# A change to a kernel

A Trainium2 kernel in Tile for eight cores. Each change is traced through the code before it is run; then its result is given, and at the end why.

## The inputs

From the reference program:

~~~python
kernel_name = 'mk_seq_postln_d1_jaxref_r4_8599d7'
~~~

The reference program's inputs, by name, type and shape, before any split over the cores:

~~~text
L0_attn_x: bfloat16 [8, 1024, 256]
L0_attn_wq: bfloat16 [256, 64]
L0_attn_bq: bfloat16 [64]
L0_attn_wk: bfloat16 [256, 64]
L0_attn_bk: bfloat16 [64]
L0_attn_wv: bfloat16 [256, 64]
L0_attn_bv: bfloat16 [64]
L0_attn_wo: bfloat16 [64, 256]
L0_attn_bo: bfloat16 [256]
L0_ffn_wqkv: bfloat16 [2, 256, 1536]
L0_ffn_q_scale: bfloat16 [2, 64]
L0_ffn_k_scale: bfloat16 [2, 64]
L0_ffn_wo: bfloat16 [2, 512, 256]
L0_ffn_ln_g: bfloat16 [2, 256]
L0_ffn_ln_b: bfloat16 [2, 256]
L0_ffn_w1: bfloat16 [2, 256, 1364]
L0_ffn_b1: bfloat16 [2, 1364]
L0_ffn_w2: bfloat16 [2, 682, 256]
L0_ffn_b2: bfloat16 [2, 256]
~~~

## The kernel

This version passes the check below.

~~~python
import ml_dtypes
import numpy as np
from concourse import mybir
DT = mybir.dt
BF = DT.bfloat16
F32 = DT.float32
AF = mybir.ActivationFunctionType
ALU = mybir.AluOpType
T = 1024
E = 256
CH = [384, 384, 256]
NCH = len(CH)
T0 = [sum(CH[:c]) for c in range(NCH)]
C = max(CH)
NT = C // 128
HID = 682
HT = 6
NEG = -1e30
LNEXP = "natural_log_exp_and_others"
def input_shard_spec():
    return {"L0_attn_x": (("core_a", "core_b", "hbm"), None, None)}
def _consts():
    d = np.arange(0, 64, 2, dtype=np.float64)
    inv = 1.0 / 10000.0 ** (d / 64)
    t = np.arange(T, dtype=np.float64)
    fr = (t[:, None].astype(np.float32) * inv[None, :].astype(np.float32)).astype(np.float64)
    base = (d + 0.4 * 64) / (1.4 * 64)
    power = (t - T // 2) / 64.0
    sc = base[None, :] ** power[:, None]
    cos, sin = np.cos(fr), np.sin(fr)
    tabs = [cos * sc, sin * sc, cos / sc, sin / sc]
    tab = np.stack([np.tile(a.T, (4, 1)) for a in tabs], axis=1)
    tab = tab.reshape(128, 4 * T)
    p = np.arange(128)
    ident = np.eye(128)
    k = p % 64
    off = np.arange(64)
    mask_l = np.where(off[None, :] >= k[:, None], 0.0, NEG)
    mask_r = np.where(off[None, :] <= k[:, None], 0.0, NEG)
    ones_d = np.zeros((128, 32))
    ones_d[:64, :16] = 1
    ones_d[64:, 16:] = 1
    ones_s = np.zeros((128, 32))
    for h in range(4):
        ones_s[32 * h : 32 * h + 32, 8 * h : 8 * h + 8] = 1
    caus = np.where(np.arange(128)[None, :] >= p[:, None], 0.0, NEG)
    shift = (p[:, None] == np.arange(128)[None, :] - 1).astype(np.float64)
    carry = np.zeros((128, 128))
    carry[127, 0] = 1
    unshift = shift.T
    uncarry = carry.T
    misc = np.concatenate(
        [ident, mask_l, mask_r, ones_d, ones_s, caus, shift, carry, unshift, uncarry], axis=1
    )
    return tab.astype(ml_dtypes.bfloat16), misc.astype(ml_dtypes.bfloat16)
def kernel(tc, ins, outs):
    nc = tc.nc
    out = outs[0]
    V, A, G, PE = nc.vector, nc.scalar, nc.gpsimd, nc.tensor
    tab_np, misc_np = _consts()
    tab_d = nc.inline_tensor(tab_np)
    misc_d = nc.inline_tensor(misc_np)
    with (
        tc.sbuf_pool(name="cst", bufs=1) as cst,
        tc.sbuf_pool(name="wrk", bufs=2) as wrk,
        tc.psum_pool(name="ps", bufs=3) as psp,
    ):
        def mm(name):
            return psp.tile([128, 512], F32, name=name, tag="mm")
        x = ins["L0_attn_x"]
        xr = x[0, :, :].rearrange("(t p) e -> p t e", p=128)
        xn = wrk.tile([128, 8, E], BF, name="xn", tag="xn", bufs=1)
        n0 = CH[0] // 128
        misc = cst.tile([128, 960], BF, name="misc")
        nc.scalar.dma_start(out=misc[:], in_=misc_d[:, :])
        nc.sync.dma_start(out=xn[:, 0:n0, :], in_=xr[:, 0:n0, :])
        ident = misc[:, 0:128]
        mask2 = misc[:, 128:256].rearrange("p (s q) -> p s q", s=2)
        ones_d = misc[:, 256:288]
        ones_s = misc[:, 288:320]
        caus = misc[:, 320:448]
        shm, crm, ush, ucr = (misc[:, 448 + 128 * i : 576 + 128 * i] for i in range(4))
        wA = cst.tile([128, 2, 128], BF, name="wA")
        wB = cst.tile([128, 2, 128], BF, name="wB")
        wq_r = ins["L0_attn_wq"][:, :].rearrange("(k p) h -> p k h", p=128)
        wk_r = ins["L0_attn_wk"][:, :].rearrange("(k p) h -> p k h", p=128)
        nc.scalar.dma_start(out=wA[:, :, 0:64], in_=wq_r)
        nc.scalar.dma_start(out=wA[:, :, 64:128], in_=wk_r)
        wv0 = cst.tile([128, 2, 64], BF, name="wv0")
        nc.scalar.dma_start(out=wv0[:], in_=ins["L0_attn_wv"][:, :].rearrange("(k p) h -> p k h", p=128))
        bqk = cst.tile([128, 2], BF, name="bqk")
        bq, bk = ins["L0_attn_bq"], ins["L0_attn_bk"]
        nc.sync.dma_start(out=bqk[0:64, 0:1], in_=bq[:].unsqueeze(1))
        nc.sync.dma_start(out=bqk[64:128, 0:1], in_=bk[:].unsqueeze(1))
        nc.sync.dma_start(out=bqk[0:64, 1:2], in_=bk[:].unsqueeze(1))
        nc.sync.dma_start(out=bqk[64:128, 1:2], in_=bq[:].unsqueeze(1))
        nc.sync.dma_start(out=xn[:, n0:8, :], in_=xr[:, n0:8, :])
        V.tensor_copy(wB[:, :, 0:64], wA[:, :, 64:128])
        V.tensor_copy(wB[:, :, 64:128], wA[:, :, 0:64])
        bqf = cst.tile([128, 2], F32, name="bqf")
        V.tensor_copy(bqf[:], bqk[:])
        woa = cst.tile([65, 257], BF, name="woa")
        V.memset(woa[0:64, 256:257], 0.0)
        V.memset(woa[64:65, 256:257], 1.0)
        nc.sync.dma_start(out=woa[0:64, 0:256], in_=ins["L0_attn_wo"][:, :])
        bvp = cst.tile([64, 65], BF, name="bvp")
        V.memset(bvp[:], 0.0)
        nc.sync.dma_start(out=bvp[:, 64:65], in_=ins["L0_attn_bv"][:].unsqueeze(1))
        bo = cst.tile([65, 256], BF, name="bo")
        nc.sync.dma_start(out=bo[64:65, :], in_=ins["L0_attn_bo"][:].unsqueeze(0))
        wqkv, wqk, w1, w2, wo = [], [], [], [], []
        tab = cst.tile([128, 4, T], BF, name="tab")
        scb = cst.tile([128, 2, 4], BF, name="scb")
        b1b = cst.tile([128, 2, 2, HT], BF, name="b1b")
        G.memset(b1b[:], 0.0)
        lnb = cst.tile([128, 2, 2, 2], BF, name="lnb")
        wst = []
        def load_qkv(l):
            a = wrk.tile([128, 2, 1024], BF, name="wst", tag="wst", bufs=1)
            wr = ins["L0_ffn_wqkv"][l].rearrange("(k p) n -> p k n", p=128)
            nc.sync.dma_start(out=a[:], in_=wr[:, :, 0:1024])
            v = cst.tile([128, 2, 512], BF, name=f"wvl{l}")
            nc.sync.dma_start(out=v[:], in_=wr[:, :, 1024:1536])
            wqkv.append(v)
            b = cst.tile([128, 2, 2, 2, 2, 128], BF, name=f"wqk{l}")
            for qk in range(2):
                for j in range(2):
                    for kh in range(2):
                        src = a[:, kh, 512 * qk + 256 * j : 512 * qk + 256 * j + 256].rearrange("p (h a d) -> p a h d", h=4, a=2)
                        G.tensor_copy(b[:, kh, qk, j].rearrange("p a (h d) -> p a h d", h=4), src)
            wqk.append(b)
        def load_ffn(l):
            a = cst.tile([128, 4, E], BF, name=f"wo{l}")
            nc.sync.dma_start(out=a[:], in_=ins["L0_ffn_wo"][l].rearrange("(k p) n -> p k n", p=128))
            wo.append(a)
            a = cst.tile([128, 2, 2 * HID], BF, name=f"w1{l}")
            nc.sync.dma_start(out=a[:], in_=ins["L0_ffn_w1"][l].rearrange("(k p) n -> p k n", p=128))
            w1.append(a)
            a = cst.tile([128, 6, E], BF, name=f"w2{l}")
            nc.sync.dma_start(out=a[:, 0:5, :], in_=ins["L0_ffn_w2"][l, 0:640].rearrange("(k p) n -> p k n", p=128))
            nc.sync.dma_start(out=a[0:42, 5, :], in_=ins["L0_ffn_w2"][l, 640:682])
            nc.sync.dma_start(out=a[42:43, 5, :], in_=ins["L0_ffn_b2"][l].unsqueeze(0))
            w2.append(a)
        load_qkv(0)
        for g in range(4):
            for qk, nm in enumerate(("L0_ffn_q_scale", "L0_ffn_k_scale")):
                nc.sync.dma_start(
                    out=scb[32 * g : 32 * g + 32, qk, :],
                    in_=ins[nm][:, :].flatten().rearrange("(g d) -> d g", d=32),
                )
        nc.sync.dma_start(out=tab[:], in_=tab_d[:, :].rearrange("p (a t) -> p a t", a=4))
        for l in range(2):
            for ag in range(2):
                o = ag * HID
                nc.sync.dma_start(
                    out=b1b[:, l, ag, 0:5],
                    in_=ins["L0_ffn_b1"][l, o : o + 640].rearrange("(i p) -> p i", p=128),
                )
                nc.sync.dma_start(
                    out=b1b[0:42, l, ag, 5:6], in_=ins["L0_ffn_b1"][l, o + 640 : o + 682].unsqueeze(1)
                )
            nc.sync.dma_start(out=lnb[:, l, 0, :], in_=ins["L0_ffn_ln_g"][l].rearrange("(k p) -> p k", p=128))
            nc.sync.dma_start(out=lnb[:, l, 1, :], in_=ins["L0_ffn_ln_b"][l].rearrange("(k p) -> p k", p=128))
        load_ffn(0)
        load_qkv(1)
        load_ffn(1)
        scf = cst.tile([128, 2, 4], F32, name="scf")
        nscf = cst.tile([128, 2, 4], F32, name="nscf")
        b1f = cst.tile([128, 2, 2, HT], F32, name="b1f")
        lnf = cst.tile([128, 2, 2, 2], F32, name="lnf")
        def small_scales():
            G.tensor_copy(scf[:], scb[:])
            G.tensor_scalar(out=nscf[:], in0=scb[:], scalar1=-1.0, scalar2=None, op0=ALU.mult)
        def small_biases():
            G.tensor_copy(b1f[:], b1b[:])
            G.tensor_copy(lnf[:], lnb[:])
        nhalf = cst.tile([128, 4], F32, name="nhalf")
        V.memset(nhalf[:], -0.5)
        lnr_b = cst.tile([128, 1], F32, name="lnr_b")
        V.memset(lnr_b[:], 0.5 * 17 * float(np.log(2.0)))
        def ln_stats(src, name):
            st = wrk.tile([128, 4, 6], F32, name="st", tag="st")
            mv = wrk.tile([128, 4, 2], F32, name="mv", tag="mv")
            rs = wrk.tile([128, 4], F32, name="rs", tag="rs")
            n = len(src)
            for i, s in enumerate(src):
                V.bn_stats(out=st[:, i, :], in_=s)
                V.bn_aggr(out=mv[:, i, :], in_=st[:, i, :])
            ve = wrk.tile([128, 4], F32, name="ve", tag="ve")
            V.tensor_scalar(out=ve[:, 0:n], in0=mv[:, 0:n, 1], scalar1=1e-5, scalar2=None, op0=ALU.add)
            G.tensor_tensor(out=rs[:, 0:n], in0=ve[:, 0:n], in1=nhalf[:, 0:n], op=ALU.pow)
            return mv, rs
        A.preload_act_table_set(LNEXP)
        X1 = [cst.tile([128, CH[c] // 128, E], BF, name=f"X1_{c}") for c in range(NCH)]
        S = [cst.tile([128, CH[c] // 128, E], BF, name=f"S_{c}") for c in range(NCH)]
        tail = cst.tile([1, NCH, 128], BF, name="tail")
        xT = wrk.tile([128, 2, T], BF, name="xT", tag="xT", bufs=1)
        qkA = cst.tile([128, T], BF, name="qkA")
        qkB = cst.tile([128, T], BF, name="qkB")
        v1 = cst.tile([128, 8, 65], BF, name="v1")
        V.memset(v1[:, :, 64:65], 1.0)
        def l0_bias():
            pb = mm("pb")
            PE.matmul(pb[0:65, 0:256], lhsT=bvp[:], rhs=woa[0:64, 0:256], start=True, stop=True)
            V.tensor_tensor(out=woa[64:65, 0:256], in0=pb[64:65, 0:256], in1=bo[64:65, :], op=ALU.add)
        def l0_proj(c):
            n, t0 = CH[c], T0[c]
            nt, i0 = n // 128, t0 // 128
            for kh in range(2):
                pt = psp.tile([128, 4, 128], BF, name="pt", tag="mm")
                for i in range(nt):
                    PE.transpose(pt[:, i, :], xn[:, i0 + i, 128 * kh : 128 * kh + 128], ident)
                V.tensor_copy(xT[:, kh, t0 : t0 + n], pt[:, 0:nt, :].rearrange("p a b -> p (a b)"))
            for w, dst, bi in ((wA, qkA, 0), (wB, qkB, 1)):
                pq = mm("pq")
                for kh in range(2):
                    PE.matmul(pq[:, 0:n], lhsT=w[:, kh, :], rhs=xT[:, kh, t0 : t0 + n], start=kh == 0, stop=kh == 1)
                A.activation(dst[:, t0 : t0 + n], pq[:, 0:n], AF.Identity, bias=bqf[:, bi : bi + 1])
            yield
            pv = mm("pv")
            for i in range(nt):
                for kh in range(2):
                    PE.matmul(
                        pv[:, 64 * i : 64 * i + 64],
                        lhsT=xT[:, kh, t0 + 128 * i : t0 + 128 * i + 128],
                        rhs=wv0[:, kh, :],
                        start=kh == 0,
                        stop=kh == 1,
                    )
            V.tensor_copy(v1[:, i0 : i0 + nt, 0:64], pv[:, 0 : 64 * nt].rearrange("p (a b) -> p a b", a=nt))
            yield
        def l0_attn(c):
            C, t0 = CH[c], T0[c]
            nt, i0 = C // 128, t0 // 128
            zp = psp.tile([128, 512], F32, name="zp", tag="o", bufs=2)
            nk = i0 + nt
            pend = None
            def av(kt, pp, n):
                PE.matmul(zp[0:65, C - n : C], lhsT=v1[:, kt, :], rhs=pp[:, 0:n], start=kt == 0, stop=kt == nk - 1)
            for kt in range(nk):
                q0 = max(128 * kt, t0)
                n = t0 + C - q0
                sp = mm("sp")
                ks = slice(128 * kt, 128 * kt + 128)
                qs = slice(q0, q0 + n)
                diag = q0 == 128 * kt
                if kt % 2 == 0:
                    PE.matmul(sp[:, 0:n], lhsT=qkB[0:64, ks], rhs=qkA[0:64, qs], start=True, stop=not diag)
                else:
                    PE.matmul(sp[:, 0:n], lhsT=qkA[64:128, ks], rhs=qkB[64:128, qs], start=True, stop=not diag)
                if diag:
                    PE.matmul(sp[:, 0:128], lhsT=ident, rhs=caus, start=False, stop=True)
                pp = wrk.tile([128, 512], BF, name="pp", tag="pp", bufs=4)
                A.activation(pp[:, 0:n], sp[:, 0:n], AF.Exp, scale=0.125)
                if pend is not None:
                    av(*pend)
                pend = (kt, pp, n)
                yield
            av(*pend)
            zs = wrk.tile([65, C], BF, name="zs", tag="zs")
            V.tensor_copy(zs[:], zp[0:65, 0:C])
            us = wrk.tile([128, NT, E], BF, name="us", tag="us", bufs=1)
            rd = wrk.tile([128, 4], F32, name="rd0", tag="rd0")
            for i in range(nt):
                yp = mm("yp")
                PE.matmul(yp[:, 0:257], lhsT=zs[:, 128 * i : 128 * i + 128], rhs=woa[:], start=True, stop=True)
                V.reciprocal(rd[:, i : i + 1], yp[:, 256:257])
                V.scalar_tensor_tensor(
                    out=us[:, i, :], in0=yp[:, 0:256], scalar=rd[:, i : i + 1], in1=xn[:, i0 + i, :],
                    op0=ALU.mult, op1=ALU.add,
                )
            yield
            mv, rs = ln_stats([us[:, i, :] for i in range(nt)], "l0")
            for i in range(nt):
                V.tensor_scalar(
                    out=X1[c][:, i, :], in0=us[:, i, :], scalar1=mv[:, i, 0:1], scalar2=rs[:, i : i + 1],
                    op0=ALU.subtract, op1=ALU.mult,
                )
            G.tensor_copy(S[c][:, :, 0:128], X1[c][:, :, 0:128])
            sh = mm("sh")
            for i in range(nt):
                k = i0 + i
                prev = X1[c][:, i - 1, 128:256] if i else (X1[c - 1][:, CH[c - 1] // 128 - 1, 128:256] if c else None)
                o = sh[:, 128 * i : 128 * i + 128]
                PE.matmul(o, lhsT=shm, rhs=X1[c][:, i, 128:256], start=True, stop=prev is None)
                if prev is not None:
                    PE.matmul(o, lhsT=crm, rhs=prev, start=False, stop=True)
            A.activation(S[c][:, :, 128:256], sh[:, 0:C].rearrange("p (a b) -> p a b", b=128), AF.Copy)
            tl = mm("tl")
            PE.matmul(tl[0:1, 0:128], lhsT=ident[:, 127:128], rhs=X1[c][:, nt - 1, 128:256], start=True, stop=True)
            V.tensor_copy(tail[:, c, :], tl[0:1, 0:128])
            yield
        def make_tabs(l, c):
            res = []
            ts = slice(T0[c], T0[c] + CH[c])
            for qk in range(2):
                ct = wrk.tile([128, 2, CH[c]], BF, name=f"ct{qk}", tag=f"ct{qk}", bufs=2)
                st = wrk.tile([128, 2, CH[c]], BF, name=f"st{qk}", tag=f"st{qk}", bufs=2)
                for h in range(2):
                    V.tensor_scalar(out=ct[:, h, :], in0=tab[:, 2 * qk, ts], scalar1=scf[:, qk, 2 * l + h : 2 * l + h + 1], scalar2=None, op0=ALU.mult)
                    sg = scf if h == 0 else nscf
                    V.tensor_scalar(out=st[:, h, :], in0=tab[:, 2 * qk + 1, ts], scalar1=sg[:, qk, 2 * l + h : 2 * l + h + 1], scalar2=None, op0=ALU.mult)
                res.append((ct, st))
            return res
        KR = [[None] * NCH for _ in range(2)]
        QR = [[None] * NCH for _ in range(2)]
        VV = [[None] * NCH for _ in range(2)]
        OT = [[None] * NCH for _ in range(2)]
        GA = [[None] * NCH for _ in range(2)]
        def transpose_in(src, dst, nt, evac):
            for kh in range(2):
                pt = psp.tile([128, 4, 128], BF, name="pt", tag="mm")
                for i in range(nt):
                    PE.transpose(pt[:, i, :], src[:, i, 128 * kh : 128 * kh + 128], ident)
                evac(dst[:, kh, :], pt[:, 0:nt, :].rearrange("p a b -> p (a b)"), kh)
        def proj(l, c):
            C = CH[c]
            hT = wrk.tile([128, 2, C], BF, name="hT", tag="hT", bufs=3)
            transpose_in(S[c], hT, C // 128, lambda o, i, kh: V.tensor_copy(o, i))
            tabs = make_tabs(l, c)
            yield
            raws = []
            ssq = mm("ssq")
            for qk in range(2):
                raw = wrk.tile([128, 2, 2, C], BF, name="raw", tag="raw", bufs=2)
                sq = wrk.tile([128, 2, 2, C], BF, name="sq", tag="sq", bufs=2)
                for j in range(2):
                    for half in range(2):
                        pq = mm("pq")
                        for kh in range(2):
                            PE.matmul(pq[:, 0:C], lhsT=wqk[l][:, kh, qk, j, half, :], rhs=hT[:, kh, :], start=kh == 0, stop=kh == 1)
                        A.activation(raw[:, j, half, :], pq[:, 0:C], AF.Copy)
                    G.tensor_tensor(out=sq[:, j], in0=raw[:, j], in1=raw[:, j], op=ALU.mult)
                    yield
                raws.append((raw, sq))
            vv = wrk.tile([128, C // 64, 256], BF, name="vv", tag="vv", bufs=3)
            for tp in range(C // 128):
                pv = mm("pv")
                for ti in range(2):
                    t = 2 * tp + ti
                    for kh in range(2):
                        for j in range(2):
                            PE.matmul(
                                pv[64 * j : 64 * j + 64, 256 * ti : 256 * ti + 256],
                                lhsT=hT[:, kh, 64 * t : 64 * t + 64],
                                rhs=wqkv[l][:, kh, 256 * j : 256 * j + 256],
                                start=kh == 0, stop=kh == 1, tile_position=(0, 64 * j),
                            )
                A.activation(vv[:, 2 * tp : 2 * tp + 2, :], pv[:].rearrange("p (a b) -> p a b", a=2), AF.Copy)
                if tp % 2 == 0:
                    yield
            VV[l][c] = vv
            for half in range(2):
                for qk in range(2):
                    for j in range(2):
                        g = 2 * qk + j
                        PE.matmul(ssq[32 * g : 32 * g + 32, 0:C], lhsT=ones_s, rhs=raws[qk][1][:, j, half, :], start=half == 0, stop=half == 1, tile_position=(0, 32 * g))
            sqc = wrk.tile([128, C], F32, name="sqc", tag="sqc", bufs=1)
            V.tensor_scalar(out=sqc[:], in0=ssq[:, 0:C], scalar1=1e-24, scalar2=None, op0=ALU.max)
            lnq = wrk.tile([128, C], F32, name="lnq", tag="lnq", bufs=1)
            A.activation(lnq[:], sqc[:], AF.Ln, scale=float(2.0**17))
            rq = wrk.tile([128, C], BF, name="rq", tag="rq")
            A.activation(rq[:], lnq[:], AF.Exp, scale=-0.5, bias=lnr_b[:])
            yield
            rbs = []
            for qk in range(2):
                rb = wrk.tile([128, 2, C], BF, name="rb", tag="rb")
                for j in range(2):
                    g = 2 * qk + j
                    src = rq[32 * g : 32 * g + 32, :].rearrange("(h r) t -> h r t", r=8)[:, 0:1, :].to_broadcast([4, 32, C])
                    nc.sync.dma_start(out=rb[:, j, :], in_=src)
                rbs.append(rb)
            for qk in range(2):
                ct, st = tabs[qk]
                raw = raws[qk][0]
                t1 = wrk.tile([128, 2, 2, C], BF, name="t1", tag="t1", bufs=1)
                t2 = wrk.tile([128, 2, 2, C], BF, name="t2", tag="t2", bufs=1)
                V.tensor_tensor(out=t1[:], in0=raw[:], in1=ct[:].unsqueeze(1).to_broadcast([128, 2, 2, C]), op=ALU.mult)
                V.tensor_tensor(out=t2[:], in0=raw[:], in1=st[:].unsqueeze(1).to_broadcast([128, 2, 2, C]), op=ALU.mult)
                V.tensor_tensor(out=t1[:, :, 0, :], in0=t1[:, :, 0, :], in1=t2[:, :, 1, :], op=ALU.add)
                V.tensor_tensor(out=t1[:, :, 1, :], in0=t1[:, :, 1, :], in1=t2[:, :, 0, :], op=ALU.add)
                fr = wrk.tile([128, 2, 2, C], BF, name=f"fr{qk}", tag=f"fr{qk}", bufs=2 + qk)
                V.tensor_tensor(out=fr[:], in0=t1[:], in1=rbs[qk][:].unsqueeze(2).to_broadcast([128, 2, 2, C]), op=ALU.mult)
                (QR if qk == 0 else KR)[l][c] = fr
                yield
        WH = {}
        for c in range(NCH):
            for i in range(CH[c] // 64):
                WH[T0[c] // 64 + i] = (c, i)
        def attend(l, c):
            C, t0 = CH[c], T0[c]
            ot = wrk.tile([128, 4, C + 1], BF, name="ot", tag="ot", bufs=3)
            if c == 0:
                G.memset(ot[:, :, 0:1], 0.0)
            else:
                G.tensor_copy(ot[:, :, 0:1], OT[l][c - 1][:, :, CH[c - 1] : CH[c - 1] + 1])
            OT[l][c] = ot
            tiles = list(range(max(0, t0 // 64 - 2), (t0 + C) // 64))
            steps = [tiles[i : i + 2] for i in range(0, len(tiles), 2)]
            for rp in range(2):
                ox = psp.tile([128, 512], F32, name="ox", tag="o", bufs=2)
                oy = psp.tile([128, 512], F32, name="oy", tag="o", bufs=2)
                dps = psp.tile([128, 512], F32, name="dps", tag="d", bufs=1)
                started = set()
                def scores(st):
                    rng = []
                    for t in st:
                        q0 = max(64 * t, t0)
                        q1 = min(64 * t + 192, t0 + C)
                        rng.append((t, q0, q1, q0 - 64 * t))
                    lt = [ti for ti, (t, q0, q1, o) in enumerate(rng) if o == 0]
                    rt = [ti for ti, (t, q0, q1, o) in enumerate(rng) if q1 == 64 * t + 192]
                    sps = [psp.tile([128, 512], F32, name="sps", tag="s", bufs=2) for _ in range(2)]
                    for sp in sps:
                        v = sp[:, 0:384].rearrange("p (t s q) -> p t s q", t=2, s=3)
                        if lt == rt:
                            PE.matmul(
                                v[:, lt[0] : lt[-1] + 1, 0:3:2, :], lhsT=ident,
                                rhs=mask2.unsqueeze(1).to_broadcast([128, len(lt), 2, 64]),
                                start=True, stop=False, skip_group_check=True,
                            )
                        else:
                            first = True
                            for tls, sd in ((lt, 0), (rt, 1)):
                                if tls:
                                    PE.matmul(
                                        v[:, tls[0] : tls[-1] + 1, 2 * sd, :], lhsT=ident,
                                        rhs=mask2[:, sd, :].unsqueeze(1).to_broadcast([128, len(tls), 64]),
                                        start=first, stop=False, skip_group_check=True,
                                    )
                                    first = False
                    for ti, (t, q0, q1, o) in enumerate(rng):
                        n = q1 - q0
                        kc, tl = WH[t]
                        kr = KR[l][kc]
                        for half in range(2):
                            for rj in ((0, 0), (1, 1), (0, 1), (1, 0)):
                                r = 2 * rp + rj[0]
                                j = rj[1]
                                PE.matmul(
                                    sps[rj[0]][64 * j : 64 * j + 64, 192 * ti + o : 192 * ti + o + n],
                                    lhsT=kr[32 * r : 32 * r + 32, j, half, 64 * tl : 64 * tl + 64],
                                    rhs=QR[l][c][32 * r : 32 * r + 32, j, half, q0 - t0 : q1 - t0],
                                    start=False, stop=half == 1 and ti == len(rng) - 1, tile_position=(32 * r, 64 * j),
                                    skip_group_check=True,
                                )
                    pts = []
                    for ri in range(2):
                        p = wrk.tile([128, 2, 192], BF, name="p", tag="p", bufs=6)
                        pf = p[:].rearrange("p a b -> p (a b)")
                        if all(q1 - q0 == 192 for _, q0, q1, _ in rng):
                            A.activation(pf, sps[ri][:, 0:384], AF.Exp, scale=8.0)
                        else:
                            for ti, (t, q0, q1, o) in enumerate(rng):
                                s = slice(192 * ti + o, 192 * ti + o + q1 - q0)
                                A.activation(pf[:, s], sps[ri][:, s], AF.Exp, scale=8.0)
                        pts.append(p)
                    return rng, pts
                def values(rng, pts, last):
                    for ti, (t, q0, q1, o) in enumerate(rng):
                        n = q1 - q0
                        fin_t = last and ti == len(rng) - 1
                        kc, tl = WH[t]
                        vv = VV[l][kc]
                        for ri, j, op in ((0, 0, ox), (1, 1, oy), (0, 1, oy), (1, 0, ox)):
                            r = 2 * rp + ri
                            PE.matmul(
                                op[64 * ri : 64 * ri + 64, q0 - t0 : q1 - t0],
                                lhsT=vv[64 * j : 64 * j + 64, tl, 64 * r : 64 * r + 64],
                                rhs=pts[ri][64 * j : 64 * j + 64, ti, o : o + n],
                                start=(ri, j) not in started, stop=fin_t, tile_position=(64 * j, 64 * ri),
                                skip_group_check=True,
                            )
                            started.add((ri, j))
                    for ti, (t, q0, q1, o) in enumerate(rng):
                        fin_t = last and ti == len(rng) - 1
                        for ri in range(2):
                            PE.matmul(
                                dps[32 * ri : 32 * ri + 32, q0 - t0 : q1 - t0],
                                lhsT=ones_d, rhs=pts[ri][:, ti, o : o + q1 - q0],
                                start=("d", ri) not in started, stop=fin_t, tile_position=(0, 32 * ri),
                                skip_group_check=True,
                            )
                            started.add(("d", ri))
                pend = None
                for st in steps:
                    cur = scores(st)
                    if pend is not None:
                        values(*pend, False)
                    pend = cur
                    yield
                values(*pend, True)
                ld = wrk.tile([64, C], F32, name="ld", tag="ld", bufs=1)
                A.activation(ld[:], dps[0:64, 0:C], AF.Ln)
                rd = wrk.tile([64, C], BF, name="rd", tag="rd")
                A.activation(rd[:], ld[:], AF.Exp, scale=-1.0)
                rdb = wrk.tile([128, 2, C], BF, name="rdb", tag="rdb")
                for j, op in ((0, ox), (1, oy)):
                    src = rd[:].rearrange("(h r) t -> h r t", r=32)[:, 16 * j : 16 * j + 1, :].to_broadcast([2, 64, C])
                    nc.sync.dma_start(out=rdb[:, j, :], in_=src)
                    V.tensor_tensor(out=ot[:, 2 * j + rp, 1 : C + 1], in0=op[:, 0:C], in1=rdb[:, j, :], op=ALU.mult)
                yield
        def residual(c, pair, lhs_rhs):
            py = mm("py")
            for k, i in enumerate(pair):
                PE.matmul(py[:, 256 * k : 256 * k + 256], lhsT=ident, rhs=S[c][:, i, :], start=True, stop=False, skip_group_check=True)
                for half in range(2):
                    o = 128 * i + 1 - half
                    ops = lhs_rhs(o, half)
                    for p, (lhs, rhs) in enumerate(ops):
                        PE.matmul(
                            py[:, 256 * k + 128 * half : 256 * k + 128 * half + 128], lhsT=lhs, rhs=rhs,
                            start=False, stop=p == len(ops) - 1, skip_group_check=True,
                        )
            n = len(pair)
            A.activation(
                S[c][:, pair[0] : pair[0] + n, :], py[:, 0 : 256 * n].rearrange("p (a b) -> p a b", a=n), AF.Copy
            )
        def pairs(c):
            nt = CH[c] // 128
            return [list(range(i, min(i + 2, nt))) for i in range(0, nt, 2)]
        def wo_res(l, c):
            ot = OT[l][c]
            tail_add(c, l, ot, wo[l], [128] * 4)
            for pair in pairs(c):
                residual(c, pair, lambda o, half: [
                    (ot[:, p, o : o + 128], wo[l][:, p, 128 * half : 128 * half + 128]) for p in range(4)
                ])
                yield
        KP = [128] * 5 + [HID - 640]
        def ffn1(l, c):
            C = CH[c]
            nt = C // 128
            mv, rs = ln_stats([S[c][:, i, :] for i in range(nt)], "f")
            hn = wrk.tile([128, nt, E], BF, name="hn", tag="hn", bufs=1)
            for i in range(nt):
                V.tensor_scalar(
                    out=hn[:, i, :], in0=S[c][:, i, :], scalar1=mv[:, i, 0:1], scalar2=rs[:, i : i + 1],
                    op0=ALU.subtract, op1=ALU.mult,
                )
            hT = wrk.tile([128, 2, C], BF, name="hT", tag="hT", bufs=3)
            transpose_in(
                hn, hT, nt,
                lambda o, i, kh: V.tensor_scalar(
                    out=o, in0=i, scalar1=lnf[:, l, 0, kh : kh + 1], scalar2=lnf[:, l, 1, kh : kh + 1],
                    op0=ALU.mult, op1=ALU.add,
                ),
            )
            ga = wrk.tile([128, HT, C + 1], BF, name="ga", tag="ga", bufs=3)
            G.memset(ga[32:64, 5, :], 1.0)
            if c == 0:
                G.memset(ga[:, :, 0:1], 0.0)
            else:
                G.tensor_copy(ga[:, 0:5, 0:1], GA[l][c - 1][:, 0:5, CH[c - 1] : CH[c - 1] + 1])
                G.tensor_copy(ga[0:43, 5, 0:1], GA[l][c - 1][0:43, 5, CH[c - 1] : CH[c - 1] + 1])
            GA[l][c] = ga
            yield
            def up(dst, o, i, m):
                for kh in range(2):
                    PE.matmul(
                        dst[0:m, 0:C], lhsT=w1[l][:, kh, o + 128 * i : o + 128 * i + m], rhs=hT[:, kh, :],
                        start=kh == 0, stop=kh == 1,
                    )
            gls = []
            for i in range(HT):
                m = KP[i]
                pg = mm("pg")
                up(pg, HID, i, m)
                gl = wrk.tile([128, C], BF, name="gl", tag="gl", bufs=HT)
                A.activation(gl[0:m, :], pg[0:m, 0:C], AF.Gelu, bias=b1f[0:m, l, 1, i : i + 1])
                gls.append(gl)
            A.preload_act_table_set(LNEXP)
            yield
            for i in range(HT):
                m = KP[i]
                pa = mm("pa")
                up(pa, 0, i, m)
                V.scalar_tensor_tensor(
                    out=ga[0:m, i, 1 : C + 1], in0=pa[0:m, 0:C], scalar=b1f[0:m, l, 0, i : i + 1], in1=gls[i][0:m, :],
                    op0=ALU.add, op1=ALU.mult,
                )
                if i % 2:
                    yield
        def gk(p):
            return 128 if p < 5 else HID - 640 + 1
        def ffn2(c):
            ga = GA[0][c]
            tail_add(c, 0, ga, w2[0], [gk(p) for p in range(HT)])
            for pair in pairs(c):
                residual(c, pair, lambda o, half: [
                    (ga[0 : gk(p), p, o : o + 128], w2[0][0 : gk(p), p, 128 * half : 128 * half + 128]) for p in range(HT)
                ])
                yield
        def tail_add(c, l, src, w, npart):
            C = CH[c]
            py = mm("pyt")
            n = len(npart)
            for p, m in enumerate(npart):
                PE.matmul(py[0:1, 0:128], lhsT=src[0:m, p, C : C + 1], rhs=w[0:m, p, 128:256], start=p == 0, stop=p == n - 1)
            V.tensor_tensor(out=tail[:, c, :], in0=tail[:, c, :], in1=py[0:1, 0:128], op=ALU.add)
        every = []
        def last_tile(c, i):
            nt = CH[c] // 128
            ga = GA[1][c]
            py = mm("py")
            PE.matmul(py[:, 0:256], lhsT=ident, rhs=X1[c][:, i, :], start=True, stop=False, skip_group_check=True)
            PE.matmul(py[:, 0:128], lhsT=ident, rhs=S[c][:, i, 0:128], start=False, stop=False, skip_group_check=True)
            PE.matmul(py[:, 128:256], lhsT=ush, rhs=S[c][:, i, 128:256], start=False, stop=False, skip_group_check=True)
            if i + 1 < nt:
                PE.matmul(py[:, 128:256], lhsT=ucr, rhs=S[c][:, i + 1, 128:256], start=False, stop=False, skip_group_check=True)
            else:
                PE.matmul(py[:, 128:256], lhsT=ucr[0:1, :], rhs=tail[:, c, :], start=False, stop=False, skip_group_check=True)
            for p in range(HT):
                PE.matmul(
                    py[:, 0:256], lhsT=ga[0 : gk(p), p, 128 * i + 1 : 128 * i + 129], rhs=w2[1][0 : gk(p), p, :],
                    start=False, stop=p == HT - 1, skip_group_check=True,
                )
            st = wrk.tile([128, 6], F32, name="fst", tag="fst")
            mv = wrk.tile([128, 2], F32, name="fmv", tag="fmv")
            ve = wrk.tile([128, 1], F32, name="fve", tag="fve")
            rs = wrk.tile([128, 1], F32, name="frs", tag="frs")
            V.bn_stats(out=st[:], in_=py[:, 0:256])
            V.bn_aggr(out=mv[:], in_=st[:])
            V.tensor_scalar(out=ve[:], in0=mv[:, 1:2], scalar1=1e-5, scalar2=None, op0=ALU.add)
            G.tensor_tensor(out=rs[:], in0=ve[:], in1=nhalf[:, 0:1], op=ALU.pow)
            mine = wrk.tile([128, E], BF, name="mine", tag="mine", bufs=4)
            V.tensor_scalar(
                out=mine[:], in0=py[:, 0:256], scalar1=mv[:, 0:1], scalar2=rs[:], op0=ALU.subtract, op1=ALU.mult
            )
            return mine
        def ffn_out(cc, c, sem):
            for i in range(CH[c] // 128):
                mine = last_tile(c, i)
                ev = every[T0[c] // 128 + i]
                cc.remote_dma_broadcast_einops(ev[:], mine[:], remote_sem=sem, repeat="R p f -> S p R f")
                yield
        def put(cc, c, sem):
            idx = [T0[c] // 128 + i for i in range(CH[c] // 128)]
            cc.wait_inc(sem, 16 * len(idx), acquire=[every[k][:] for k in idx])
            for k in idx:
                nc.sync.dma_start(out=out[:, 128 * k : 128 * k + 128, :].rearrange("r p e -> p r e"), in_=every[k][:])
        def chain(*gens):
            for g in gens:
                yield from g
        def merge(items):
            live = [[g, n, 0] for g, n in items]
            while live:
                it = min(live, key=lambda e: (e[2] + 0.5) / e[1])
                try:
                    next(it[0])
                    it[2] += 1
                except StopIteration:
                    live.remove(it)
        def stage(k, c, cc):
            if k == 0:
                return chain(l0_proj(c), l0_attn(c)), 4 + (T0[c] + CH[c]) // 128
            l = (k - 1) // 3
            k = (k - 1) % 3
            if k == 0:
                return proj(l, c), 10
            if k == 1:
                return chain(attend(l, c), wo_res(l, c)), 12
            if l == 0:
                return chain(ffn1(0, c), ffn2(c)), 7
            return chain(ffn1(1, c), ffn_out(cc, c, sems[c])), 8
        def slot(n, cc=None):
            merge([stage(n - c, c, cc) for c in range(NCH) if 0 <= n - c < 7])
        with tc.manual_schedule(engines={mybir.EngineType.Activation}):
            l0_bias()
            small_scales()
            for n in range(6):
                slot(n)
                if n == 1:
                    small_biases()
            ev_tags = ["xn", "xT", "wst"] + [f"ev{k}" for k in range(3, 8)]
            for k in range(8):
                every.append(wrk.tile([128, 8, E], BF, name="every", tag=ev_tags[k], bufs=1))
            with tc.collective(replica_groups=[list(range(8))], shared_outs=[e[:] for e in every], sems=NCH) as cc:
                sems = list(cc.sems)
                for n in range(6, 7 + NCH - 1):
                    slot(n, cc)
                for c in range(NCH):
                    put(cc, c, sems[c])
~~~

## The check

Each version is built for the chip and then run in the instruction-level simulator with its race detector on. The run must end, and the outputs must be finite and agree with the reference within bounds. A version can fail by a data race, a semaphore race, a deadlock, NaN or inf, wrong values, a read of memory that it has not written, or a refusal by the build. The simulator fills memory that was never written with NaN and refuses most reads of bytes that still belong to an earlier tile. Tile gives a tile its slot at its first write; tiles of one tag take their slots in the order in which the code first writes them, while other ready work may be reordered; a deadlock over slots is found when the kernel is built. The race detector takes semaphore waits and drains, with what follows from them, as order. Queue order serves between TensorE's matmuls and transposes, except in the row-tile case below; on another engine it does not order a compute instruction's write after an earlier compute instruction's read, whatever the distance. It also counts as data races, when nothing orders them, two engines on one PSUM bank and 32-partition quadrant, reads included; two matmuls from different row tiles of one tiling mode into one bank and quadrant; and two Pool instructions in which different Q7 cores both read or both write the same 16 partitions, the cores being counted from each operand's start partition. A wait on an engine's compute instruction covers its earlier compute instructions. Most reads of SBUF or PSUM bytes last written under another tensor's name are refused, padding included.

## Change 1, to the kernel above

~~~diff
--- before.py
+++ after.py
@@ -8,7 +8,7 @@
 ALU = mybir.AluOpType
 T = 1024
 E = 256
-CH = [384, 384, 256]
+CH = [256, 256, 256, 256]
 NCH = len(CH)
 T0 = [sum(CH[:c]) for c in range(NCH)]
 C = max(CH)
~~~

### Trace

1. The diff has one hunk. `CH = [384, 384, 256]` becomes `[256, 256, 256, 256]`, so NCH goes 3→4, T0 = 0, 256, 512, 768, C = 256 and NT = 2. It touches the per-chunk tiles (X1, S, tail, hT, raw, sq, vv, fr, ot, ga and others), the sem count `sems=NCH`, and the slot loop, whose last n is 9.

2. Shapes. 256 is a multiple of 128, and the widths of `pq`, `zp` and `ox` shrink to 256 of 512 columns. `residual` gets one pair per chunk. `for tp in range(C // 128)` makes 2 trips and covers 4 windows. Per-chunk SBUF tiles shrink, so no space sum is needed. These fit.

3. Attention windows. For c=0 the tiles are 0..3. Step [0,1] has q1-q0 = 192 for both, so `lt == rt`. Step [2,3] has rt empty, and `if tls` skips it. For c=1 the tiles are 2..7; step [2,3] has lt empty, so the right mask comes first with `start=first`. No empty index arises.

4. Slot schedule. `stage(n - c, c, cc)` runs all c with 0 <= n-c < 7. `proj` is stage 1 or stage 4. Formerly c was at most 2, so n-c=1 and n-c=4 could not both occur: they need chunks three apart. Now n=4 holds proj(1,0) (c=0, k=4), ffn of chunk 1, attend(0,2) and proj(0,3) (c=3, k=1). Two projections run in one merge.

5. Merge order at n=4. Both projections have weight 10, and the key is `(e[2] + 0.5) / e[1]`. They therefore advance in step, proj(1,0) first on ties. By resumption: 1 hT and tables; 2 and 3 raw q0; 4 and 5 raw q1; 6 vv; 7 ssq, Ln and Exp; 8 rotation of q0; 9 rotation of q1.

6. Question: does `vv` with `bufs=3` still suffice? VV[0][3] is the fifth vv tile and needs the slot of VV[0][1]. attend(0,2) last reads that in its 6th resumption (key 5.5/12 = 0.46), before the vv write at 5.5/10 = 0.55. At n=5, VV[1][1] replaces VV[0][2] with the same margin. This one holds. `fr0` with 2 slots also holds: the last scores come at 6.5/12 = 0.54, before the rotation at 0.75.

7. Question: does `raw` hold, with `tag="raw", bufs=2`? First writes in code order are raw q0 of (1,0), raw q0 of (0,3), raw q1 of (1,0), raw q1 of (0,3). The first two fill both slots at key 0.15. The third comes at 0.35, while in the code the last reads of q0 are the t1/t2 products at 0.75.

8. Can reordering rescue it? `manual_schedule` names only Activation, so VectorE work may move up. The products `t1 = raw*ct` and `t2 = raw*st` need no `rb`, so those for (1,0) q0 could run early and free one raw slot for raw q1 of (1,0).

9. The fourth raw, q1 of (0,3), then needs another release. Either raw q0 of (0,3) or raw q1 of (1,0) must be multiplied into a new `t1`. But t1 has `bufs=1`, and its slot is held by (1,0) q0 until `fr` is formed from `in1=rbs[qk]`. That rb comes by DMA from `rq`, which `A.activation(rq[:], lnq[:], AF.Exp...)` writes in resumption 7.

10. ScalarE keeps code order. `A.activation(raw[:, j, half, :], ...)` for q1 of (0,3), at 0.35, stands ahead of the Ln and Exp of (1,0) at 0.65. So the raw copy waits for a slot, the slot waits for t1, t1 waits for rq, and rq waits behind the raw copy. The cycle closes.

11. `sq`, also `bufs=2`, repeats it. Four sq tiles are wanted, and their readers are the ssq matmuls of resumption 7. ssq takes an `mm` slot only after the earlier-written `pq` tiles of that tag, whose evacuations are the blocked ScalarE copies.

12. Remaining places. `every` reuses xn, xT and wst, whose last uses lie at n=3 or earlier, before `every` is made. `sems` has one per chunk, and `put` waits 16*2 for two broadcasts. These look consistent but come later.

13. Weighing: slots n=0..3 hold one projection each and look sound. At n=4 the raw/t1 cycle exists on any reordering that keeps ScalarE and tag order, so it should be met while slots are assigned in the build, before any value is computed. The forecast is a deadlock over slots.

Verdict before the run: it deadlocks (chance of passing: 4 in 100).

### Result

The version deadlocked.

~~~text
concourse.bass_interp.DeadlockException: Deadlock detected!
Tile st1_2225 (needed by I-2227, InstTensorScalarPtr from kernel.py::302) is waiting for a slot of tag 'st1' (without tag= or offset=, a tile's tag is its name) of pool 'wrk' (bufs=2); all of that tag's slots are held by st1_1565, st1_1586.
Tile ga_2971 (needed by I-2972, InstMemset from kernel.py::550) is waiting for a slot of tag 'ga' (without tag= or offset=, a tile's tag is its name) of pool 'wrk' (bufs=3); all of that tag's slots are held by ga_1613, ga_2252, ga_2946.
Tile ct1_2224 (needed by I-2226, InstTensorScalarPtr from kernel.py::300) is waiting for a slot of tag 'ct1' (without tag= or offset=, a tile's tag is its name) of pool 'wrk' (bufs=2); all of that tag's slots are held by ct1_1564, ct1_1585.
Tile sps_1862 (needed by I-1864, InstMatmult from kernel.py::417) is waiting for a slot of tag 's' of pool 'ps' (bufs=2); all of that tag's slots are held by sps_1818, sps_1819.
Tile t1_2089 (needed by I-2091, InstTensorTensor from kernel.py::378) is waiting for a slot of tag 't1' (without tag= or offset=, a tile's tag is its name) of pool 'wrk' (bufs=1); all of that tag's slots are held by t1_2075.
Tile raw_1796 (needed by I-1801, InstActivation from kernel.py::332) is waiting for a slot of tag 'raw' (without tag= or offset=, a tile's tag is its name) of pool 'wrk' (bufs=2); all of that tag's slots are held by raw_1666, raw_1785.
Tile sq_1786 (needed by I-1795, InstTensorTensor from kernel.py::333) is waiting for a slot of tag 'sq' (without tag= or offset=, a tile's tag is its name) of pool 'wrk' (bufs=2); all of that tag's slots are held by sq_1655, sq_1667.
Tile pq_1848 (needed by I-1849, InstMatmult from kernel.py::331) is waiting for a slot of tag 'mm' of pool 'ps' (bufs=3); all of that tag's slots are held by pq_1798, pq_1802, pq_1844.
[cut]
~~~

## Trying a fix

Steps 4 and 7 to 10 found it: raw_1796 is the fourth raw, blocked on I-1801 behind raw_1666 and raw_1785; t1_2075 holds the only t1. Chunks three apart also pair attends at n=5 and ffns at n=6, so an empty stage 4 must separate the layers.

~~~diff
--- before.py
+++ after.py
@@ -655,4 +655,8 @@
             if k == 0:
                 return chain(l0_proj(c), l0_attn(c)), 4 + (T0[c] + CH[c]) // 128
+            if k == 4:
+                return chain(), 1
+            if k > 4:
+                k -= 1
             l = (k - 1) // 3
             k = (k - 1) % 3
@@ -665,5 +669,5 @@
             return chain(ffn1(1, c), ffn_out(cc, c, sems[c])), 8
         def slot(n, cc=None):
-            merge([stage(n - c, c, cc) for c in range(NCH) if 0 <= n - c < 7])
+            merge([stage(n - c, c, cc) for c in range(NCH) if 0 <= n - c < 8])
         with tc.manual_schedule(engines={mybir.EngineType.Activation}):
             l0_bias()
@@ -678,5 +682,5 @@
             with tc.collective(replica_groups=[list(range(8))], shared_outs=[e[:] for e in every], sems=NCH) as cc:
                 sems = list(cc.sems)
-                for n in range(6, 7 + NCH - 1):
+                for n in range(6, 8 + NCH - 1):
                     slot(n, cc)
                 for c in range(NCH):
~~~

Layer 0 projects at n=1..4 and layer 1 at n=5..8; attends and ffns are likewise never paired, which also removes the gl cycle waiting at n=6. The last n is 10. No space is added. ScalarE keeps code order and had reached n=4, so slots 0 to 3 are likely sound. The remaining risk lies in the collective with four semaphores and in values not yet computed; a pass is likely. Chance of passing: 83 in 100.

The patched version passed the check.

The run confirms that the build now finds slots and that the values agree, with all four chunks of 256 kept; the patched version was not run on a chip. The patch cures the fault and gives up the overlap of the layers' like stages, in a pipeline one slot longer. "must separate the layers" is too strong: chaining the two projections inside n=4 would also part them. That the paired attends and ffns would have failed was not tested.

## Why change 1 failed

The deciding rule is Tile's: tiles of one tag are first written in code order, and a slot is freed only after its tile's last reader, so two interleaved copies of a stage can want more slots than one copy does. Here one cycle closes through ScalarE, which keeps code order: the fourth `raw` copy stands ahead of the Ln and Exp through which alone `t1`, and with it a `raw` slot, can be freed. Before the change these lines were protected by NCH=3: n-c could not be 1 and 4 in one slot, so one projection at a time used the two slots of `raw` and of `sq` and the one slot of `t1`.

On a chip. The build stops while the instructions are being ordered, so no program exists and nothing reaches a chip.

The trace in hindsight. The forecast was right. Step 4 decided it, by finding two projections in slot n=4; steps 7 to 10 followed the chain that the message bears out. One false detail, which changes nothing, is in step 13: "slots n=0..3 hold one projection each". Slot n=0 holds none, since `k == 0` gives only `l0_proj` and `l0_attn`; n=1, 2 and 3 hold one each. The message also answers step 8: the slots of `raw` are held by raw_1666 and raw_1785, the second and third in code order, so the first, q0 of (1,0), had been freed early, yet `t1` stopped the next release. Step 11's `sq` wait is confirmed as well. The patched version keeps four chunks and has at most one projection in a slot, so neither cycle can form.

To carry over. When a change adds a chunk to a software pipeline that runs several stages in one merge, list which stage numbers now meet in one slot, and count the tiles of each shared tag that two copies of the same stage hold live against its `bufs`, keeping the fixed engine's order in the chain.
